# A change to a kernel

A Trainium2 kernel in raw Bass. Each change is traced through the code before it is run; then its result is given, and at the end why.

## The inputs

From the reference program:

~~~python
kernel_name = 'mk_metaformer_d4_conv_nchw256_r4_b543c5'
~~~

The reference program's inputs, by name, type and shape:

~~~text
x: float32 [8, 64, 32, 32]
L0_conv_bn_gamma: float32 [64]
L0_conv_bn_beta: float32 [64]
L0_conv_wk: float32 [64, 64]
L0_conv_bk: float32 [64]
L0_conv_wq: float32 [64, 64]
L0_conv_bq: float32 [64]
L0_conv_wv: float32 [64, 64]
L0_conv_bv: float32 [64]
L0_conv_w_fc1: float32 [2, 2]
L0_conv_b_fc1: float32 [2]
L0_conv_w_fc2: float32 [2, 2]
L0_conv_b_fc2: float32 [2]
L0_conv_w_se: float32 [2]
L0_conv_b_se: float32 []
L0_conv_w_rep: float32 [64, 64]
L0_conv_b_rep: float32 [64]
L0_ffn_gate_w: float32 [64, 16]
L0_ffn_gate_b: float32 [16]
L0_ffn_w1: float32 [16, 64, 128]
L0_ffn_w2: float32 [16, 64, 128]
L0_ffn_w3: float32 [16, 128, 64]
L1_conv_w1: float32 [16, 64]
L1_conv_w2: float32 [64, 16]
L1_conv_w_exp: float32 [8, 16]
L1_conv_weight: float32 [8, 64, 64, 3, 3]
L1_ffn_Wg: float32 [64, 8]
L1_ffn_bg: float32 [8]
L1_ffn_W1: float32 [8, 64, 256]
L1_ffn_b1: float32 [8, 256]
L1_ffn_W2: float32 [8, 256, 64]
L1_ffn_b2: float32 [8, 64]
L2_conv_conv_w: float32 [16, 64]
L2_conv_conv_b: float32 [16]
L2_conv_conv_k_w: float32 []
L2_conv_conv_k_b: float32 []
L2_conv_conv_k2_w: float32 []
L2_conv_conv_k2_b: float32 []
L2_conv_conv_kernel_w: float32 [25]
L2_conv_conv_kernel_b: float32 [25]
L2_conv_conv_kernel2_w: float32 [9]
L2_conv_conv_kernel2_b: float32 [9]
L2_conv_fuse_w: float32 [32, 16]
L2_conv_fuse_b: float32 [32]
L2_conv_adap_b: float32 [16]
L2_conv_atrous_b: float32 [16]
L2_ffn_Wg: float32 [64, 8]
L2_ffn_bg: float32 [8]
L2_ffn_W1: float32 [8, 64, 256]
L2_ffn_b1: float32 [8, 256]
L2_ffn_W2: float32 [8, 256, 64]
L2_ffn_b2: float32 [8, 64]
L3_conv_offset_w: float32 [18, 64, 3, 3]
L3_conv_offset_b: float32 [18]
L3_conv_deform_w: float32 [64, 64, 3, 3]
L3_conv_gn_gamma: float32 [64]
L3_conv_gn_beta: float32 [64]
L3_ffn_gate_w: float32 [64, 16]
L3_ffn_gate_b: float32 [16]
L3_ffn_w1: float32 [16, 64, 128]
L3_ffn_w2: float32 [16, 64, 128]
L3_ffn_w3: float32 [16, 128, 64]
~~~

## The kernel

This version passes the check below. Parts that the changes do not touch are left out, as marked.

~~~python
from contextlib import ExitStack
import numpy as np
import concourse.bass as bass
from concourse import mybir
ALU = mybir.AluOpType
ACT = mybir.ActivationFunctionType
F32 = mybir.dt.float32
F32R = mybir.dt.float32r
AX = mybir.AxisListType
P = 128
B, C, H, W = 8, 64, 32, 32
HALVES = 2
IMAGES = B // HALVES
PIX = H * W
N = IMAGES * PIX
TILES = N // P
BANK = 512
# ... lines 18 to 25 left out
CHUNK = 256
CHUNKS = N // CHUNK
SLOTS = HALVES * CHUNK // P
LOW_GATES = 32
GATE_ROWS = LOW_GATES + 16
LOWEST = -3.0e38
LN_TILES = 4
def spread(ap, axis, count):
    shape = list(ap.shape)
    shape.insert(axis, count)
    return ap.unsqueeze(axis).broadcast_to(shape)
def layer_norm(k, turn, eps, loads, router=None):
    nc, x, xn = k.nc, k.x, k.xn
    WIDE = LN_TILES * P
    STEPS = N // WIDE
    ROWS = LN_TILES * HALVES
    t = turn * STEPS
    s, g = k.ln, k.gt
    with ExitStack() as ctx:
        def sb(name, shape):
            return ctx.enter_context(nc.sbuf_tensor(f"ln{turn}_{name}", shape, F32))
        def ps(name, shape):
            return ctx.enter_context(nc.psum_tensor(f"ln{turn}_{name}", shape, F32))
# ... lines 49 to 54 left out
        if router:
            top_two, w = router
            raw = ps("raw", [P, TILES, HALVES * top_two.experts])
# ... lines 58 to 65 left out
        def cols(i):
            return slice(i * WIDE, (i + 1) * WIDE)
        def staggered(*stages):
            for n in range(STEPS + len(stages) - 1):
                for behind, stage in enumerate(stages):
                    if 0 <= n - behind < STEPS:
                        stage(n - behind)
        @block.tensor
        def _(pe):
# ... lines 75 to 99 left out
            def route(i):
                if i == 0:
                    pe.wait_ge(w.loaded, w.all)
# ... lines 103 to 108 left out
            staggered(means, variances, scales, *([route] if router else []))
# ... lines 110 to 112 left out
        def _(act):
            def squares(i):
                act.wait_ge(s.mean, t + i + 1)
                act.copy(xn[:, cols(i)], mean[:, i % 2, :]).then_inc(s.centred, 1)
# ... lines 117 to 119 left out
            def deviations(i):
                act.wait_ge(s.var, t + i + 1)
                if i >= 2:
                    act.wait_ge(s.scale, t + i - 1)
                act.activation(dev[:, i % 2, :], var[:, i % 2, 0:P], ACT.Sqrt,
                               bias=k.eps[eps][0:ROWS]).then_inc(s.dev, 1)
            def highs(i):
                act.wait_ge(s.normed, t + i + 1)
# ... lines 128 to 135 stand in the diff
        def _(dve):
            def scales(i):
                dve.wait_ge(s.dev, t + i + 1)
                if i >= 2:
                    dve.wait_ge(s.wide, t + i - 1)
                dve.reciprocal(scale[:, i % 2, :], dev[:, i % 2, :]).then_inc(s.scale, 1)
            def norm(i):
# ... lines 143 to 146 left out
            def lows(i):
                for h in range(HALVES):
                    half, other = slice(h * C, (h + 1) * C), slice((1 - h) * C, (2 - h) * C)
                    dve.wait_ge(g.high, (k.mixtures * STEPS + i) * HALVES + h + 1)
                    dve.tensor_tensor(k.parts[other, h, cols(i)], xn[half, cols(i)],
                                      k.parts[half, h, cols(i)].bitcast(F32), ALU.subtract)
            if router:
                staggered(scales, norm, lows)
                dve.wait_ge(g.logits, (k.mixtures + 1) * STEPS)
                dve.tensor_tensor(top_two.logits[:],
                                  raw[:].rearrange("p t (h e) -> p (t h) e", e=top_two.experts),
                                  spread(w.router_bias[:], 1, HALVES * TILES), ALU.add)
            else:
                staggered(scales, norm)
        if router:
            @block.gpsimd
# ... lines 163 to 188 stand in the diff
    STEPS = 17
    def __init__(self, k, ctx, m):
        def sb(name, *shape):
            return ctx.enter_context(k.nc.sbuf_tensor(f"gt{k.mixtures}_{name}", [P, *shape], F32))
        E, T = m.experts, HALVES * TILES
        self.k, self.experts = k, E
        self.logits = sb("logits", T, E)
        self.gate = k.gate[:, 0:T * E].rearrange("p (t e) -> p t e", e=E)
        self.equal, self.rank = sb("equal", T, E), sb("rank", T, E)
# ... lines 198 to 200 left out
        self.step = k.mixtures * self.PARTS * self.STEPS
    def turn(self, part):
        return self.k.mixtures * self.PARTS + part + 1
    def tiles(self, part):
        start, end = ((0,) + self.TILES)[part:part + 2]
        return slice(start, end), end - start
# ... lines 207 to 210 left out
    def find(self, dve, part, i):
        own, T = self.tiles(part)
        E, logits, best, equal = self.experts, self.logits[:, own, :], self.best[i][:, 0:T], self.equal[:, 0:T, :]
        self.done(dve, dve.tensor_reduce(best, logits, AX.X, ALU.max))
        self.done(dve, dve.tensor_tensor(equal, logits, spread(best, 2, E), ALU.is_equal))
        self.done(dve, dve.tensor_tensor(self.rank[:, 0:T, :], equal, spread(self.k.countdown[:, 0:E], 1, T),
                                         ALU.mult))
    def mark(self, dve, part, i):
        own, T = self.tiles(part)
        logits, hot, rank, place = self.logits[:, own, :], self.one_hot[i][:, 0:T, :], self.rank[:, 0:T, :], self.place[:, 0:T]
        self.done(dve, dve.tensor_reduce(place, rank, AX.X, ALU.max))
        self.done(dve, dve.tensor_tensor(hot, rank, spread(place, 2, self.experts), ALU.is_equal))
        if i == 0:
            self.done(dve, dve.scalar_tensor_tensor(out=logits, in0=hot, scalar=LOWEST, in1=logits,
                                                    op0=ALU.mult, op1=ALU.add))
        else:
            dve.tensor_tensor(self.small[:, 0, 0:T], self.best[1][:, 0:T], self.best[0][:, 0:T],
                              ALU.subtract).then_inc(self.k.gt.gap, 1)
    def exponential(self, act, part):
        act.wait_ge(self.k.gt.gap, self.turn(part))
        T = self.tiles(part)[1]
        act.activation(self.small[:, 1, 0:T], self.small[:, 0, 0:T], ACT.Exp).then_inc(self.k.gt.exp, 1)
    def share(self, dve, part):
        T = self.tiles(part)[1]
        exp, second, total = (self.small[:, i, 0:T] for i in (1, 2, 3))
        dve.wait_ge(self.k.gt.exp, self.turn(part))
        self.done(dve, dve.tensor_scalar(second, exp, 1.0, None, ALU.add))
        self.done(dve, dve.reciprocal(total, second))
        self.done(dve, dve.tensor_tensor(second, exp, total, ALU.mult))
        self.done(dve, dve.tensor_tensor(self.equal[:, 0:T, :], self.one_hot[0][:, 0:T, :],
                                         spread(total, 2, self.experts), ALU.mult))
    def gates(self, dve, part):
        own, T = self.tiles(part)
        self.done(dve, dve.tensor_tensor(self.rank[:, 0:T, :], self.one_hot[1][:, 0:T, :],
                                         spread(self.small[:, 2, 0:T], 2, self.experts), ALU.mult))
        self.done(dve, dve.tensor_tensor(self.gate[:, own, :], self.equal[:, 0:T, :], self.rank[:, 0:T, :], ALU.add))
def mixture(k, turn, m, w, swiglu, top_two, last_layer):
    nc, x = k.nc, k.x
    E = m.experts
    COLS = HALVES * CHUNK
    F = m.hidden // P
    RING = 4
    LAG = 3
    ACTS = 1 if swiglu else F
    PACE = 2 * E // 7
    REST = slice(COLS // 2, COLS)
    split = ((0, slice(0, COLS)),) if swiglu else ((0, slice(0, REST.start)), (1, slice(0, COLS)))
    s = k.mx
    eb, rb, hb, gb, cb, db = (k.mx_base[n] for n in ("expert", "gelu", "swiglu", "tile", "step", "picked"))
    with ExitStack() as ctx:
        def sb(name, shape, dt=F32):
            return ctx.enter_context(nc.sbuf_tensor(f"mx{turn}_{name}", shape, dt))
        def ps(name, shape):
            return ctx.enter_context(nc.psum_tensor(f"mx{turn}_{name}", shape, F32))
# ... lines 265 to 271 stand in the diff
        turned = ps("turned", [E, COLS])
        block = ctx.enter_context(nc.Block())
        def loop(eng, step):
            step(0, 0, None)
            step(1, 1, 0)
            with eng.Fori(1, CHUNKS // 2, 1) as pair:
                step(2 * pair, 0, 2 * pair - 1)
                step(2 * pair + 1, 1, 2 * pair)
        def follows(n, count):
            return not (isinstance(n, int) and n < count)
        @block.tensor
        def _(pe):
            def first_layer(i, e):
                n = i * E + e
                tokens = k.parts[:, :, bass.ds(i * CHUNK, CHUNK)]
                for f in range(2):
                    if follows(n, 2):
                        if swiglu and f == 1:
                            pe.wait_ge(s.hidden, hb + n - 1)
                        else:
                            pe.wait_ge(s.act, gb + (n - 2) * ACTS + f + 1)
                    place = slice((e * 2 + f) * P, (e * 2 + f + 1) * P)
                    pe.matmul(first[:, e % 2, f, :], w.high[:, place], tokens, start=True, stop=False)
                    pe.matmul(first[:, e % 2, f, :], w.low[:, place], tokens,
                              start=False, stop=True).then_inc(s.first, 1)
# ... lines 297 to 308 stand in the diff
                pe.wait_ge(s.low, eb + n + 1)
                if not swiglu:
                    pe.wait_ge(s.low_rest, rb + n + 1)
                if e == 0 and follows(i, 2):
                    pe.wait_ge(s.added, cb + i - 1)
                for f in range(F):
                    for part in (high, low):
                        last = pe.matmul(out[:, bank, :], w.second_parts[:, e * F + f, :],
                                         part[:, e % RING, f, :], start=(e == 0 and f == 0 and part is high),
                                         stop=(e == E - 1 and f == F - 1 and part is low))
                last.then_inc(s.second, 1)
# ... lines 320 to 326 stand in the diff
                                        own_gates[:, q, :], k.identity[:])
                last.then_inc(s.gates_turned, 1)
            def step(i, bank, before):
                for e in range(E):
                    first_layer(i, e)
                    spread_gates(i, e, bank)
                    if e >= LAG:
# ... lines 334 to 340 stand in the diff
            for e in range(E - LAG, E):
                second_layer(CHUNKS - 1, e, 1)
        @block.scalar
        def _(act):
            def activate(i, e):
                n = i * E + e
                for f in range(ACTS):
                    act.wait_ge(s.first, 2 * eb + 2 * n + f + 1)
                    if follows(n, RING) and f == 0:
                        act.wait_ge(s.low, eb + n - RING + 1)
                        if not swiglu:
                            act.wait_ge(s.low_rest, rb + n - RING + 1)
                    if swiglu:
                        ins = act.activation(hidden[:, e % RING, f, :], first[:, e % 2, f, :], ACT.Silu)
                    else:
                        ins = act.activation(hidden[:, e % RING, f, :], first[:, e % 2, f, :], ACT.Gelu,
                                             bias=w.bias1[:, e * F + f:e * F + f + 1])
                    ins.then_inc(s.act, 1)
            def split_high(i, e):
                n = i * E + e
                for f, cols in split:
                    if swiglu:
                        act.wait_ge(s.hidden, hb + n + 1)
                    else:
                        act.wait_ge(s.gated, gb + n * F + f + 1)
# ... lines 366 to 376 stand in the diff
                    activate(i, e)
                    if e > 0:
# ... lines 379 to 385 stand in the diff
        def _(dve):
            def multiply(i, e):
                n = i * E + e
                dve.wait_ge(s.spread, eb + n + 1)
                for f in range(F):
                    own = hidden[:, e % RING, f, :]
                    dve.wait_ge(s.act, gb + n * ACTS + f + 1)
                    dve.tensor_tensor(own, spread_gate[:], own, ALU.mult).then_inc(s.gated, 1)
                if swiglu:
                    dve.wait_ge(s.first, 2 * eb + 2 * n + 2)
                    dve.wait_ge(s.gated, gb + n + 1)
                    dve.tensor_tensor(own, first[:, e % 2, 1, :], own, ALU.mult).then_inc(s.hidden, 1)
            def split_rest(i, e):
# ... lines 399 to 401 left out
                if follows(n, RING):
                    dve.wait_ge(s.second, eb + n - RING + 1)
                dve.tensor_copy(high[:, e % RING, 0, REST], own).then_inc(s.high_rest, 1)
                dve.wait_ge(s.high_rest, rb + n + 1)
                dve.tensor_tensor(low[:, e % RING, 0, REST], own, high[:, e % RING, 0, REST].bitcast(F32),
                                  ALU.subtract).then_inc(s.low_rest, 1)
            def pick_gates(i):
                if follows(i, 1):
                    dve.wait_ge(s.gates_turned, db + i)
# ... lines 411 to 419 stand in the diff
                            dve.wait_ge(s.added_high, HALVES * (cb + i) + h + 1)
                        ins = dve.tensor_tensor(place, place, out[part * C:(part + 1) * C, bank,
# ... lines 422 to 428 stand in the diff
                if n == 2 * PACE:
                    top_two.mark(dve, 1, 0)
                if n == 3 * PACE:
                    top_two.find(dve, 1, 1)
                if n == 4 * PACE:
                    top_two.mark(dve, 1, 1)
                if n == 5 * PACE:
                    top_two.share(dve, 1)
# ... lines 437 to 453 stand in the diff
            dve.memset(k.gate[:, HALVES * TILES * E:(HALVES * TILES + SLOTS) * E], 0.0)
            for i in range(2):
                top_two.find(dve, 0, i)
                top_two.mark(dve, 0, i)
# ... lines 458 to 465 stand in the diff
                n = i * E + e
                for f, cols in split:
                    pool.wait_ge(s.high, gb + n * F + f + 1)
                    last = pool.tensor_tensor(low[:, e % RING, f, cols], hidden[:, e % RING, f, cols],
                                              high[:, e % RING, f, cols].bitcast(F32), ALU.subtract)
                last.then_inc(s.low, 1)
            def step(i, bank, before):
# ... lines 473 to 475 left out
        if last_layer:
            @block.sync
            def _(sp):
                for j in range(IMAGES):
                    sp.wait_ge(s.added, cb + (j + 1) * PIX // CHUNK)
                    store_image(k, sp, j)
                sp.wait_ge(k.stored, 16 * HALVES * IMAGES)
    k.mx_base["expert"] += E * CHUNKS
    k.mx_base["gelu"] += 0 if swiglu else E * CHUNKS
    k.mx_base["swiglu"] += E * CHUNKS if swiglu else 0
    k.mx_base["tile"] += E * CHUNKS * F
    k.mx_base["step"] += CHUNKS
    k.mx_base["picked"] += CHUNKS + 1
def conv0(k, layer, turn):
# ... lines 490 to 492 left out
    GROUPS = TILES // GROUP
    with ExitStack() as ctx:
        def sb(name, shape):
            return ctx.enter_context(nc.sbuf_tensor("c0_" + name, shape, F32))
# ... lines 497 to 505 left out
        qv = sb("qv", [P, TILES, 2 * P])
        key_t = sb("key_t", [P, TILES, P])
        query = sb("query", [P, N])
        key_max, key_sum, key_scale = sb("key_max", [P, IMAGES]), sb("key_sum", [P, IMAGES]), sb("key_scale", [P, IMAGES])
        q_max, q_sum = sb("q_max", [P, TILES, QUADS]), sb("q_sum", [P, TILES, QUADS])
# ... lines 511 to 515 left out
        ps = ctx.enter_context(nc.psum_tensor("c0_ps", [P, 8, BANK], F32))
# ... lines 517 to 521 left out
        def _(pe):
# ... lines 523 to 535 left out
            for g in range(2 * GROUPS):
# ... lines 537 to 540 left out
                if g >= 2:
                    pe.wait_ge(s.turned, g - 1)
# ... lines 543 to 547 left out
                if g == GROUPS + 1:
                    pe.wait_ge(s.turned, GROUPS)
# ... lines 550 to 579 left out
            pe.wait_ge(s.turned, 2 * GROUPS)
            for c in range(N // BANK):
                if c >= 2:
                    pe.wait_ge(s.added, c - 1)
# ... lines 584 to 586 left out
        def _(act):
# ... lines 588 to 599 left out
            for g in range(2 * GROUPS):
# ... lines 601 to 603 left out
                act.copy(to, ps[:, 6 + g % 2, :]).then_inc(s.turned, 1)
# ... lines 605 to 607 left out
        def _(dve):
# ... lines 609 to 618 left out
            for g in range(GROUPS):
                dve.wait_ge(s.qv_ps, g + 1)
                b = 2 + 2 * (g % 2)
                dve.tensor_tensor(qv[:, g * GROUP:(g + 1) * GROUP, :],
                                  ps[:, b:b + 2, :].rearrange("p b (t c) -> p (b t) c", t=2),
                                  spread(bqv[:], 1, GROUP), ALU.add).then_inc(s.qv, 1)
            for r in range(4):
                dve.wait_ge(s.qv, 2 * (r + 1))
                done(dve.tensor_reduce(q_max[:, r * 8:(r + 1) * 8, :], q_quarter(r), AX.X, ALU.max))
                dve.tensor_tensor(q_quarter(r), q_quarter(r), spread(q_max[:, r * 8:(r + 1) * 8, :], 3, HK),
                                  ALU.subtract).then_inc(s.q_shift, 1)
# ... lines 630 to 643 left out
            dve.tensor_reduce(rows[:], context[:], AX.X, ALU.add).then_inc(s.small, 1)
# ... lines 645 to 669 left out
            dve.tensor_copy(gate_row[:].rearrange("p (t c) -> p t c", c=HK),
                            spread(tiny[:, 1, 0:16], 2, HK)).then_inc(s.small, 1)
# ... lines 672 to 675 left out
            dve.tensor_scalar(context_t[:].rearrange("p j c -> p (j c)"), ps[0:HK, 2, :], b_se[0:HK], None,
                              ALU.add).then_inc(s.small, 1)
# ... lines 678 to 683 left out
            for c in range(N // BANK):
                dve.wait_ge(s.out_ps, c + 1)
                place = x[:, c * BANK:(c + 1) * BANK]
                dve.scalar_tensor_tensor(out=place, in0=ps[:, 6 + c % 2, :], scalar=b_rep, in1=place,
                                         op0=ALU.add, op1=ALU.add).then_inc(s.added, 1)
    return turn + 1
def batch_norm(k, halves, gamma, beta):
    nc, xn, s = k.nc, k.xn, k.bn
    with ExitStack() as ctx:
# ... lines 693 to 695 left out
        ps = ctx.enter_context(nc.psum_tensor("bn_ps", [P, 2], F32))
# ... lines 697 to 708 left out
        def _(dve):
# ... lines 710 to 720 left out
            dve.scalar_tensor_tensor(out=own[:, 1:2], in0=own[:, 2:3], scalar=own[:, 2:3], in1=own[:, 3:4],
                                     op0=ALU.mult, op1=ALU.add).then_inc(s.own, 1)
            dve.wait_ge(s.both, 1)
            done(dve.tensor_copy(both[:, 0:2], ps[:]))
            dve.scalar_tensor_tensor(out=both[:, 2:3], in0=both[:, 0:1], scalar=both[:, 0:1], in1=both[:, 1:2],
                                     op0=ALU.mult, op1=ALU.subtract).then_inc(s.neg_var, 1)
# ... lines 727 to 732 left out
def conv1(k, layer, turn):
# ... lines 734 to 737 left out
    PAD = W + 2
# ... lines 739 to 741 left out
    with ExitStack() as ctx:
        def sb(name, shape):
            return ctx.enter_context(nc.sbuf_tensor("c1_" + name, shape, F32))
# ... lines 745 to 756 left out
        ps = ctx.enter_context(nc.psum_tensor("c1_ps", [P, RING, BANK], F32))
# ... lines 758 to 767 left out
        def _(act):
            act.wait_ge(s.cleared, 1)
            for j in range(IMAGES):
                act.copy(padded[:, j, 1:1 + H, 1:1 + W], image[:, j]).then_inc(s.padded, 1)
# ... lines 772 to 777 left out
        def _(pe):
# ... lines 779 to 784 left out
            for c in range(2 * IMAGES):
# ... lines 786 to 788 left out
                if c >= RING:
                    pe.wait_ge(s.added, c - RING + 1)
# ... lines 791 to 796 left out
        def _(dve):
# ... lines 798 to 805 left out
            dve.tensor_reduce(total[:], cells[:].rearrange("p (j c) -> p j c", c=CELLS), AX.X,
                              ALU.add).then_inc(s.total, 1)
# ... lines 808 to 830 left out
            for c in range(2 * IMAGES):
                dve.wait_ge(s.out_ps, c + 1)
                place = x[:, c * BANK:(c + 1) * BANK]
                dve.tensor_tensor(place, place, ps[:, c % RING, :], ALU.add).then_inc(s.added, 1)
    return turn + 1
def conv2(k, layer, turn):
    nc, x, xn, s = k.nc, k.x, k.xn, k.c2
    K, TAPS, A, ATAPS = 5, 25, 3, 9
    PAD = W + 4
    Q = HALVES * CM
    HALF = H // 2
    with ExitStack() as ctx:
        def sb(name, shape):
            return ctx.enter_context(nc.sbuf_tensor("c2_" + name, shape, F32))
# ... lines 845 to 859 left out
        def _(pe):
# ... lines 861 to 872 left out
            for c in range(2 * IMAGES):
                j, y = c // 2, (c % 2) * HALF
                q = slice(j * Q, (j + 1) * Q)
                if c >= 2:
                    pe.wait_ge(s.added, c - 1)
# ... lines 878 to 905 left out
        def _(pool):
# ... lines 907 to 909 left out
            for t in range(1, ATAPS):
                pool.wait_ge(s.product, t + 1)
                pool.wait_ge(s.far, t)
                pool.tensor_tensor(far[:], far[:], product[:, t % 2], ALU.add).then_inc(s.far, 1)
        @block.vector
        def _(dve):
# ... lines 916 to 920 left out
            dve.tensor_reduce(total[:], xn[:].rearrange("p (j n) -> p j n", n=PIX), AX.X,
                              ALU.add).then_inc(s.total, 1)
# ... lines 923 to 942 left out
            for c in range(2 * IMAGES):
                dve.wait_ge(s.out_ps, c + 1)
                place = x[:, c * BANK:(c + 1) * BANK]
                dve.scalar_tensor_tensor(out=place, in0=out_ps[:, c % 2, :], scalar=fuse_b, in1=place,
                                         op0=ALU.add, op1=ALU.add).then_inc(s.added, 1)
# ... lines 948 to 950 left out
QTILES = PIX // P
REACH = 2
XTILES = QTILES + 1
TAP_GROUP = 3
def conv3(k, layer, turn):
    nc, x, xn, s = k.nc, k.x, k.xn, k.c3
    GN = 2
    PAD = W + 2
    HALF = H // 2
    with ExitStack() as ctx:
        def sb(name, shape, dt=F32):
            return ctx.enter_context(nc.sbuf_tensor("c3_" + name, shape, dt))
# ... lines 963 to 991 left out
def offsets(k, PAD, HALF, w_off, off_b, coords, flag):
# ... lines 993 to 996 left out
    with ExitStack() as ctx:
        high, low = (ctx.enter_context(nc.sbuf_tensor(f"c3_padded_{n}", [P, IMAGES, PAD, PAD], F32R))
# ... lines 999 to 1003 left out
        ps = ctx.enter_context(nc.psum_tensor("c3_off_ps", [P, 2, BANK], F32))
        turned = ctx.enter_context(nc.psum_tensor("c3_turned", [P, 4, BANK], F32))
# ... lines 1006 to 1011 left out
        def _(pool):
            pool.memset(w_parts[:, :, ROWS:LOW_ROW].bitcast(F32), 0.0).then_inc(s.filled, 1)
            for j in range(IMAGES):
                for part in (high, low):
                    pool.memset(part[:, j].bitcast(F32), 0.0).then_inc(s.cleared, 1)
        @block.scalar
        def _(act):
            act.wait_ge(k.fetched_sem, k.fetched)
            act.copy(w_parts[:, :, 0:ROWS], w_off[:]).then_inc(s.w_high, 1)
            for j in range(IMAGES):
                act.wait_ge(s.cleared, 2 * j + 2)
                act.copy(inner(high, j), image(j)).then_inc(s.high, 1)
# ... lines 1024 to 1028 left out
        def _(pe):
# ... lines 1030 to 1041 left out
            for t in range(TILES):
# ... lines 1043 to 1045 left out
                if t % PER_BANK == PER_BANK - 1:
                    last.then_inc(s.turned, 1)
# ... lines 1048 to 1050 left out
        def _(dve):
# ... lines 1052 to 1057 left out
            dve.wait_ge(s.w_high, 1)
            dve.tensor_tensor(w_parts[:, :, LOW_ROW:LOW_ROW + ROWS], w_off[:], w_parts[:, :, 0:ROWS].bitcast(F32),
                              ALU.subtract).then_inc(s.w_low, 1)
            for j in range(IMAGES):
                dve.wait_ge(s.high, j + 1)
                dve.tensor_tensor(inner(low, j), image(j), inner(high, j).bitcast(F32),
                                  ALU.subtract).then_inc(s.padded, 1)
            for c in range(N // BANK):
                dve.wait_ge(s.off_high, c + 1)
                own = off[:, c * BANK:(c + 1) * BANK]
                dve.tensor_tensor(own, own, ps[LOW_ROW:LOW_ROW + ROWS, c % 2, :], ALU.add).then_inc(s.off, 1)
            dve.wait_ge(s.turned, TILES // PER_BANK)
# ... lines 1070 to 1082 left out
def sample(k, name, s, blocks, w_deform, coords, base, ints, sums, flag):
    nc, xn = k.nc, k.xn
    items = [(ty, h, q0, q1) for ty in range(QTILES) for h in range(HALVES) for q0, q1 in blocks[ty]]
    first = [i == 0 or items[i - 1][:2] != it[:2] for i, it in enumerate(items)]
    last_of = [i + 1 == len(items) or items[i + 1][:2] != it[:2] for i, it in enumerate(items)]
    G = TAPS // TAP_GROUP
    ITEMS, STEPS, SUMS, VALUES = len(items), len(items) * G, HALVES * QTILES, XTILES * G
    VCOLS = TAP_GROUP * C
    RMAX = max(q1 - q0 + 1 for _, _, q0, q1 in items) * TILE_ROWS
    EDGE = REACH + 1
    assert ITEMS % 2 == 0 and STEPS % 2 == 0
    with ExitStack() as ctx:
        def sb(nm, shape, dt=F32):
            return ctx.enter_context(nc.sbuf_tensor(f"c3_{name}_{nm}", shape, dt))
# ... lines 1097 to 1101 left out
        weights = sb("weights", [P, 2, TAP_GROUP, RMAX * W])
        matrix = sb("matrix", [P, 2, TAP_GROUP, RMAX * W])
        turned = ctx.enter_context(nc.psum_tensor(f"c3_{name}_turned", [P, 2, TAP_GROUP, BANK], F32))
# ... lines 1105 to 1117 left out
        def _(pe):
# ... lines 1119 to 1127 left out
            def turn(j, n):
                q0, q1 = items[n // G][2:]
                pe.wait_ge(s.weights, 1 + j * STEPS + n + 1)
                pe.wait_ge(s.matrix, 1 + j * STEPS + max(n - 1, 0))
# ... lines 1132 to 1135 left out
                last.then_inc(s.turned, 1)
            def multiply(j, n):
                i, g = n // G, n % G
                ty, h, q0, q1 = items[i]
                pe.wait_ge(s.matrix, 1 + j * STEPS + n + 1)
# ... lines 1141 to 1160 left out
        def _(act):
            def body(j):
                act.wait_ge(s.used, 1 + j * STEPS)
                for v in range(VALUES):
                    q, g = v // G, v % G
                    act.wait_ge(s.values_ps, 1 + j * VALUES + v + 1)
                    act.copy(values[:, q, g, :], sum_ps[:, v % 2, 0:HALVES * VCOLS]).then_inc(s.values, 1)
                for n in range(STEPS):
                    q0, q1 = items[n // G][2:]
                    width = (q1 - q0 + 1) * P
                    act.wait_ge(s.turned, 1 + j * STEPS + n + 1)
                    act.wait_ge(s.used, 1 + j * STEPS + max(n - 1, 0))
                    act.copy(matrix[:, n % 2, :, 0:width], turned[:, n % 2, :, 0:width]).then_inc(s.matrix, 1)
            run(act, body)
        @block.gpsimd
        def _(pool):
            def body(j):
                pool.wait_ge(s.position, 1 + j + 1)
                for i, (ty, h, q0, q1) in enumerate(items):
# ... lines 1180 to 1185 left out
                    pool.tensor_tensor(dist[:, i % 2, :, W:W + rows], spread(own[:, :, 0], 2, rows),
                                       spread(ints[:, start:start + rows], 1, TAPS),
                                       ALU.subtract).then_inc(s.dist, 1)
            run(pool, body)
        @block.vector
        def _(dve):
            def body(j):
# ... lines 1193 to 1195 left out
                def negate(i):
                    dve.wait_ge(s.dist, 1 + j * ITEMS + i + 1)
                    dve.wait_ge(s.weights, 1 + j * STEPS + G * max(i - 1, 0))
# ... lines 1199 to 1201 left out
                def hat(i):
                    dve.wait_ge(s.hats, 1 + j * ITEMS + i + 1)
                    dve.tensor_scalar(hats[:, i % 2, :, 0:used(i)], hats[:, i % 2, :, 0:used(i)], 1.0, 0.0,
                                      ALU.add, ALU.max).then_inc(s.hatted, 1)
                def weigh(n):
# ... lines 1207 to 1210 left out
                    dve.wait_ge(s.turned, 1 + j * STEPS + max(n - 1, 0))
                    dve.tensor_tensor(
                        weights[:, n % 2, :, 0:rows * W].rearrange("p t (r c) -> p t r c", c=W),
                        spread(own[:, :, W:W + rows], 3, W), spread(own[:, :, 0:W], 2, rows),
                        ALU.mult).then_inc(s.weights, 1)
                def keep(i):
                    ty, h = items[i][:2]
                    dve.wait_ge(s.used, 1 + j * STEPS + (i + 1) * G)
# ... lines 1219 to 1222 left out
                    else:
                        dve.tensor_tensor(place, place, source, ALU.add).then_inc(s.summed, 1)
# ... lines 1225 to 1228 left out
                dve.tensor_tensor(position[:], coords[:, bass.ds(j * QTILES, QTILES), :],
                                  spread(base[:], 1, QTILES), ALU.add).then_inc(s.position, 1)
# ... lines 1231 to 1246 left out
def group_norm(k, sums, pairs, gamma, beta):
    nc, x, s = k.nc, k.x, k.c3
    STATS = PIX // BANK
    with ExitStack() as ctx:
        def sb(name, shape):
            return ctx.enter_context(nc.sbuf_tensor("gn_" + name, shape, F32))
        y = sb("y", [P, N])
        stats, own, group = sb("stats", [P, IMAGES * STATS, 6]), sb("own", [P, IMAGES, 4]), sb("group", [P, 7, IMAGES])
        ps = ctx.enter_context(nc.psum_tensor("gn_ps", [P, 2, BANK], F32))
# ... lines 1256 to 1269 left out
        def _(act):
            for g in range(N // BANK):
                act.wait_ge(s.y_ps, g + 1)
                act.copy(y[:, g * BANK:(g + 1) * BANK], ps[:, g % 2, :]).then_inc(s.y, 1)
# ... lines 1274 to 1280 left out
        def _(dve):
# ... lines 1282 to 1295 left out
            dve.tensor_tensor(own[:, :, 1], own[:, :, 1], own[:, :, 3], ALU.add).then_inc(s.own, 1)
# ... lines 1297 to 1299 left out
            dve.tensor_tensor(group[:, 2], group[:, 3], group[:, 1], ALU.subtract).then_inc(s.neg_var, 1)
# ... lines 1301 to 1304 left out
            dve.tensor_scalar(group[:, 6], group[:, 4], -1.0, beta, ALU.mult, ALU.add).then_inc(s.affine, 1)
            for j in range(IMAGES):
                dve.wait_ge(s.relu, j + 1)
                place = x[:, j * PIX:(j + 1) * PIX]
                dve.tensor_tensor(place, place, y[:, j * PIX:(j + 1) * PIX], ALU.add)
# ... lines 1310 to 1339 left out
def mixture_loads(k, layer):
    w, ins = k.w, k.ins
    swiglu = layer in (0, 3)
    m = SWIGLU if swiglu else GELU
    E = m.experts
    w.first = w.first_room[:, 0:2 * P * E]
    w.router = w.router_room[:, 0:HALVES * E]
    w.router_bias = w.router_bias_room[:, 0:E]
    copies = [(w.first[0:C], ins[f"f{layer}_first"]), (w.first[C:P], ins[f"f{layer}_first"]),
# ... lines 1349 to 1353 left out
    w.all += 16 * len(copies)
    return [(to, source, w.loaded) for to, source in copies]
def ffn(k, layer, turn, last_layer):
# ... lines 1357 to 1359 left out
    with ExitStack() as ctx:
        k.parts = ctx.enter_context(nc.sbuf_tensor(f"parts{layer}", [P, HALVES, N], F32R))
        w.high = ctx.enter_context(nc.sbuf_tensor(f"high{layer}", [P, 2 * P * m.experts], F32R))
        w.low = ctx.enter_context(nc.sbuf_tensor(f"low{layer}", [P, 2 * P * m.experts], F32R))
        tiles = m.experts * m.hidden // P
        w.second_parts = ctx.enter_context(nc.sbuf_tensor(f"second_parts{layer}", [P, tiles, 2 * C], F32R))
        w.bias2_parts = None if swiglu else ctx.enter_context(
            nc.sbuf_tensor(f"bias2_parts{layer}", [GATE_ROWS, 2 * C], F32R))
        top_two = TopTwo(k, ctx, m)
        layer_norm(k, turn, 1e-5, pending_loads(k), router=(top_two, w))
        mixture(k, k.mixtures, m, w, swiglu, top_two, last_layer)
        k.mixtures += 1
class Network:
    pass
class Weights:
    pass
# ... lines 1376 to 1379 left out
        self.squared = new("ln_squared")
        self.var = new("ln_var")
        self.dev = new("ln_dev")
        self.scale = new("ln_scale")
        self.wide = new("ln_wide")
        self.normed = new("ln_normed")
class GateSignals:
# ... lines 1387 to 1392 stand in the diff
        self.step = new("gt_step")
class MixtureSignals:
    def __init__(self, new):
        self.own_gates = new("mx_own_gates")
        self.gates_turned = new("mx_gates_turned")
        self.gate_high = new("mx_gate_high")
        self.gate_low = new("mx_gate_low")
        self.first = new("mx_first")
        self.spread = new("mx_spread")
# ... lines 1402 to 1404 left out
        self.high = new("mx_high")
        self.high_rest = new("mx_high_rest")
        self.low = new("mx_low")
# ... lines 1408 to 1410 left out
        self.added = new("mx_added")
# ... lines 1412 to 1418 left out
class Conv0Signals:
    def __init__(self, new):
# ... lines 1421 to 1430 left out
        self.turned = new("c0_turned")
# ... lines 1432 to 1436 left out
        self.added = new("c0_added")
        self.step = new("c0_step")
class Conv1Signals:
    def __init__(self, new):
# ... lines 1441 to 1449 left out
        self.added = new("c1_added")
        self.step = new("c1_step")
class Conv2Signals:
    def __init__(self, new):
# ... lines 1454 to 1464 left out
        self.added = new("c2_added")
        self.step = new("c2_step")
class Conv3Signals:
    def __init__(self, new):
# ... lines 1469 to 1471 left out
        self.w_high = new("c3_w_high")
        self.w_low = new("c3_w_low")
        self.high = new("c3_high")
# ... lines 1475 to 1477 left out
        self.turned = new("c3_turned")
# ... lines 1479 to 1490 left out
class SampleSignals:
    def __init__(self, new, name):
# ... lines 1493 to 1499 left out
        self.weights = new(f"{name}_weights")
        self.turned = new(f"{name}_turned")
# ... lines 1502 to 1504 left out
        self.all = [self.staged, self.position, self.values_ps, self.values, self.dist, self.hats, self.hatted, self.weights, self.turned, self.matrix, self.used, self.summed]
def build(nc, ins, out, plan):
    with ExitStack() as ctx:
        def sb(name, shape, dt=F32):
            return ctx.enter_context(nc.sbuf_tensor(name, shape, dt))
        def new(name):
            return ctx.enter_context(nc.semaphore(name))
        k = Network()
        k.nc, k.ins, k.out = nc, ins, out
        k.x = sb("x", [P, N])
        k.xn = sb("xn", [P, N])
        k.gate = sb("gate", [P, (HALVES * TILES + SLOTS) * SWIGLU.experts])
        k.selection = sb("selection", [GATE_ROWS, SWIGLU.experts * P], F32R)
# ... lines 1518 to 1537 left out
        k.w.loaded = ctx.enter_context(nc.semaphore("w_loaded"))
        k.w.all = 0
        k.mixtures = 0
# ... lines 1541 to 1563 left out
def lay_out(inputs):
# ... lines 1565 to 1621 left out
    for layer in (0, 3):
        p = f"L{layer}_ffn_"
        E = SWIGLU.experts
        first = np.stack([f(p + "w1"), f(p + "w2")], axis=1)
# ... lines 1626 to 1631 left out
        E = GELU.experts
# ... lines 1633 to 1647 left out
    ins = {name: nc.dram_tensor(f"in_{name}", a.shape, mybir.dt.from_np(a.dtype), kind="ExternalInput").ap()
           for name, a in arrays.items()}
# ... lines 1650 to 1653 left out
~~~

## The check

Each version is built for the chip and then run in the instruction-level simulator with its race detector on. The run must end, and the outputs must be finite and agree with the reference within bounds. A version can fail by a data race, a semaphore race, a deadlock, NaN or inf, wrong values, a read of memory that it has not written, or a refusal by the build. The simulator fills memory that was never written with NaN and refuses most reads of bytes that still belong to an earlier tile.

## Change 1, to the kernel above

~~~diff
--- before.py
+++ after.py
@@ -128,8 +128,14 @@
                 for h in range(HALVES):
                     half = slice(h * C, (h + 1) * C)
                     act.copy(k.parts[half, h, cols(i)], xn[half, cols(i)]).then_inc(g.high, 1)
+            def weights(i):
+                if i == 0:
+                    act.wait_ge(w.loaded, w.all)
+                size = w.first.shape[1]
+                piece = slice(i * size // STEPS, (i + 1) * size // STEPS)
+                act.copy(w.high[:, piece], w.first[:, piece]).then_inc(g.first_high, 1)
             if router:
-                staggered(squares, deviations, no_stage, highs)
+                staggered(squares, deviations, weights, highs)
             else:
                 staggered(squares, deviations)
         @block.vector
@@ -163,26 +169,26 @@
             def _(pool):
                 size = w.first.shape[1]
                 pool.wait_ge(w.loaded, w.all)
-                pool.tensor_copy(w.high[:, 0:size], w.first[:]).then_inc(g.w_high, 1)
-                pool.wait_ge(g.w_high, 2 * k.mixtures + 1)
-                pool.tensor_tensor(w.low[:, 0:size], w.first[:], w.high[:, 0:size].bitcast(F32), ALU.subtract)
                 second = w.second[:, 0:w.second_parts.shape[1] * C].rearrange("p (n c) -> p n c", c=C)
                 if w.bias2_parts is not None:
                     pool.tensor_copy(w.bias2_parts[:, 0:C], w.bias2[:])
                 pool.tensor_copy(w.second_parts[:, :, 0:C], second).then_inc(g.w_high, 1)
-                pool.wait_ge(g.w_high, 2 * k.mixtures + 2)
+                pool.wait_ge(g.w_high, k.mixtures + 1)
                 pool.tensor_tensor(w.second_parts[:, :, C:2 * C], second, w.second_parts[:, :, 0:C].bitcast(F32),
                                    ALU.subtract)
                 if w.bias2_parts is not None:
                     pool.tensor_tensor(w.bias2_parts[:, C:2 * C], w.bias2[:], w.bias2_parts[:, 0:C].bitcast(F32),
+                                       ALU.subtract)
+                for i in range(STEPS):
+                    pool.wait_ge(g.first_high, k.mixtures * STEPS + i + 1)
+                    piece = slice(i * size // STEPS, (i + 1) * size // STEPS)
+                    pool.tensor_tensor(w.low[:, piece], w.first[:, piece], w.high[:, piece].bitcast(F32),
                                        ALU.subtract)
                 if k.mixtures == 0:
                     E = SWIGLU.experts
                     pool.tensor_tensor(k.selection[:].rearrange("p (e c) -> p e c", c=P),
                                        spread(k.identity[0:GATE_ROWS, 0:E], 2, P),
                                        spread(k.identity[0:GATE_ROWS, LOW_GATES:LOW_GATES + E], 2, P), ALU.add)
-def no_stage(i):
-    pass
 class TopTwo:
     TILES = (2 * SLOTS, HALVES * TILES)
     PARTS = len(TILES)
@@ -265,7 +271,7 @@
         hidden = sb("hidden", [P, RING, F, COLS])
         high, low = sb("hidden_high", [P, RING, F, COLS], F32R), sb("hidden_low", [P, RING, F, COLS], F32R)
         own_gates = sb("own_gates", [P, SLOTS, E])
-        gate_parts = sb("gate_parts", [GATE_ROWS, COLS], F32R)
+        gate_parts = sb("gate_parts", [GATE_ROWS, 2, COLS], F32R)
         first = ps("first", [P, 2, 2, COLS])
         spread_gate = ps("spread_gate", [P, COLS])
         out = ps("out", [P, 2, COLS])
@@ -297,12 +303,12 @@
             def spread_gates(i, e, bank):
                 n = i * E + e
                 if e == 0:
-                    pe.wait_ge(s.gate_low, cb + i + 1)
+                    pe.wait_ge(s.gate_low, db + i + 1)
                 if follows(n, 1):
                     pe.wait_ge(s.gated, gb + n * F)
                 if e == E - 1 and not swiglu:
-                    pe.matmul(out[:, bank, :], w.bias2_parts[:], gate_parts[:], start=False, stop=False)
-                pe.matmul(spread_gate[:], k.selection[:, e * P:(e + 1) * P], gate_parts[:],
+                    pe.matmul(out[:, bank, :], w.bias2_parts[:], gate_parts[:, bank, :], start=False, stop=False)
+                pe.matmul(spread_gate[:], k.selection[:, e * P:(e + 1) * P], gate_parts[:, bank, :],
                           start=True, stop=True).then_inc(s.spread, 1)
             def second_layer(i, e, bank):
                 n = i * E + e
@@ -320,7 +326,7 @@
             def turn_gates(i):
                 pe.wait_ge(s.own_gates, db + i + 1)
                 if follows(i, 1):
-                    pe.wait_ge(s.gate_low, cb + i)
+                    pe.wait_ge(s.gate_low, db + i)
                 for q in range(SLOTS):
                     tile, half = q // HALVES, q % HALVES
                     last = pe.transpose(turned[:, half * CHUNK + tile * P:half * CHUNK + (tile + 1) * P],
@@ -334,7 +340,7 @@
                         second_layer(i, e - LAG, bank)
                     elif before is not None:
                         second_layer(before, E - LAG + e, 1 - bank)
-                    if e == E - 2:
+                    if e == E // 2 - 2:
                         turn_gates(i + 1)
             turn_gates(0)
             loop(pe, step)
@@ -366,11 +372,12 @@
                     if follows(n, RING) and f == 0:
                         act.wait_ge(s.second, eb + n - RING + 1)
                     act.copy(high[:, e % RING, f, cols], hidden[:, e % RING, f, cols]).then_inc(s.high, 1)
+            def high_gates(i, bank):
+                act.wait_ge(s.gates_turned, db + i + 1)
+                if follows(i, 2):
+                    act.wait_ge(s.spread, eb + (i - 1) * E)
+                act.copy(gate_parts[0:E, bank, :], turned[:]).then_inc(s.gate_high, 1)
             def step(i, bank, before):
-                act.wait_ge(s.gates_turned, db + i + 1)
-                if before is not None:
-                    act.wait_ge(s.spread, eb + i * E)
-                act.copy(gate_parts[0:E, :], turned[:]).then_inc(s.gate_high, 1)
                 for e in range(E):
                     if isinstance(i, int) and i * E + e == 5 * PACE - 1:
                         top_two.exponential(act, 1)
@@ -379,7 +386,10 @@
                         split_high(i, e - 1)
                     elif before is not None:
                         split_high(before, E - 1)
+                    if e == E // 2:
+                        high_gates(i + 1, 1 - bank)
             top_two.exponential(act, 0)
+            high_gates(0, 0)
             loop(act, step)
             split_high(CHUNKS - 1, E - 1)
         @block.vector
@@ -411,9 +421,9 @@
                 tiles = k.gate[:, bass.ds(i * SLOTS * E, SLOTS * E)]
                 dve.tensor_scalar(own_gates[:].rearrange("p t e -> p (t e)"), tiles, 1.0, None,
                                   ALU.mult).then_inc(s.own_gates, 1)
-            def add(i, bank):
+            def add(i, bank, parts):
                 dve.wait_ge(s.second, eb + (i + 1) * E)
-                for part in range(2):
+                for part in parts:
                     for h in range(HALVES):
                         place = x[h * C:(h + 1) * C, bass.ds(i * CHUNK, CHUNK)]
                         if part == 1:
@@ -422,7 +432,12 @@
                                                                   h * CHUNK:(h + 1) * CHUNK], ALU.add)
                         if part == 0:
                             ins.then_inc(s.added_high, 1)
-                ins.then_inc(s.added, 1)
+                        elif h == HALVES - 1:
+                            ins.then_inc(s.added, 1)
+            def low_gates(i, bank):
+                dve.wait_ge(s.gate_high, db + i + 1)
+                dve.tensor_tensor(gate_parts[LOW_GATES:LOW_GATES + E, bank, :], turned[:],
+                                  gate_parts[0:E, bank, :].bitcast(F32), ALU.subtract).then_inc(s.gate_low, 1)
             def other_gates(n):
                 if n == PACE:
                     top_two.find(dve, 1, 0)
@@ -437,17 +452,16 @@
                 if n == 6 * PACE:
                     top_two.gates(dve, 1)
             def step(i, bank, before):
-                dve.wait_ge(s.gate_high, cb + i + 1)
-                dve.tensor_tensor(gate_parts[LOW_GATES:LOW_GATES + E, :], turned[:],
-                                  gate_parts[0:E, :].bitcast(F32), ALU.subtract).then_inc(s.gate_low, 1)
                 for e in range(E):
                     multiply(i, e)
                     if not swiglu:
                         split_rest(i, e)
-                    if e == E - 3:
+                    if e == 0:
                         pick_gates(i + 1)
-                    if e == LAG + 1 and before is not None:
-                        add(before, 1 - bank)
+                    if e == E // 2 + 1:
+                        low_gates(i + 1, 1 - bank)
+                    if LAG <= e < LAG + 2 and before is not None:
+                        add(before, 1 - bank, [e - LAG])
                     if isinstance(i, int) and i < 2:
                         other_gates(i * E + e)
             dve.memset(gate_parts[:].bitcast(F32), 0.0)
@@ -458,8 +472,9 @@
             top_two.share(dve, 0)
             top_two.gates(dve, 0)
             pick_gates(0)
+            low_gates(0, 0)
             loop(dve, step)
-            add(CHUNKS - 1, 1)
+            add(CHUNKS - 1, 1, [0, 1])
         @block.gpsimd
         def _(pool):
             def split_low(i, e):
@@ -1387,6 +1402,7 @@
     def __init__(self, new):
         self.logits = new("gt_logits")
         self.high = new("gt_high")
+        self.first_high = new("gt_first_high")
         self.w_high = new("gt_w_high")
         self.gap = new("gt_gap")
         self.exp = new("gt_exp")
~~~

### Trace

1. The hunks, in order.
   - ScalarE norm stage: `weights(i)` copies a piece of `w.first` into `w.high` and increments the new `g.first_high`; it replaces `no_stage`.
   - GpSimd: the whole `w.high` copy goes, `w.low` is made per piece, and the `w_high` wait becomes `k.mixtures + 1`.
   - `gate_parts` becomes `[GATE_ROWS, 2, COLS]`.
   - TensorE `spread_gates` reads `gate_parts[:, bank, :]` and waits on `gate_low` at `db + i + 1`; `turn_gates` waits at `db + i` and moves from `e == E - 2` to `e == E // 2 - 2`.
   - ScalarE: `high_gates(i, bank)` moves to the step before, at `e == E // 2`, plus `high_gates(0, 0)`.
   - VectorE: `add` is split by part; `low_gates` is new at `e == E // 2 + 1`; `pick_gates(i + 1)` moves from `e == E - 3` to `e == 0`.
   - New semaphore `gt_first_high`.

2. Weight pieces. N = 4096 and WIDE = 512, so STEPS = 8. Each layer norm with a router increments `first_high` 8 times, and GpSimd waits for `k.mixtures * 8 + i + 1`. For mixture 0 the values are 1 to 8; for mixture 1, 9 to 16. `piece` is the same slice expression on both sides, and i = 7 ends at `size`. ScalarE waits on `w.loaded` at i = 0. `w.high` is made whole before `w.low` reads each piece, with the cross-engine wait in place. All operands are in SBUF, so no PSUM operand bars GpSimd here. `w_high` now rises once per mixture (`second_parts`), matching `k.mixtures + 1`.

3. Could the staggered stages make a cycle there? GpSimd waits only on ScalarE, and `weights` waits only on the loads, so none arises from these lines. The bodies of the left-out stages are not needed for this.

4. Counters in the mixture. CHUNKS = 16. `high_gates` and `low_gates` each run for i = 0 to 16, which is 17 increments, and `mx_base["picked"] += CHUNKS + 1` is 17. So `db` is the right base for `gate_high` and `gate_low`; `cb` would have been short by one per mixture.

5. `gate_parts` banks. `high_gates(i + 1, 1 - bank)` overwrites the bank read in step i - 1. It waits `s.spread >= eb + (i + 1 - 1) * E = eb + i * E`, so every spread of step i - 1 has completed. The bias matmul is issued before the last spread, and MATMULs complete in program order, as the Trainium skill states for TensorE. The low rows are written after `gate_high`, which follows that same wait. The reuse holds.

6. `turned`. `turn_gates(i + 1)` waits `gate_low >= db + i + 1`, reached when `low_gates(i)` is done; that itself waited for `high_gates(i)`. Both readers are finished before the overwrite. ScalarE and VectorE read the bank one after the other by `gate_high`.

7. Is there a deadlock in the new order? In step i VectorE runs `multiply(i, 0)`, then `pick_gates(i + 1)`, which waits `gates_turned >= db + i + 1`, met by `turn_gates(i)` in step i - 1. TensorE at `e == E // 2 - 2` waits `own_gates >= db + i + 2`, met by that pick. ScalarE at `E // 2` and VectorE at `E // 2 + 1` then follow. Spreads of step i + 1 need `gate_low db + i + 2`, met by step i. No circular wait shows.

8. `add`. Its wait is `eb + (before + 1) * E`. TensorE issues the last three second layers of `before` at e = 0, 1, 2, so e = LAG = 3 can proceed. The two parts run at e = 3 and 4, `added_high` rises twice per chunk, and `added` rises once, at `h == HALVES - 1` of part 1. This keeps the old totals.

9. Does the moved `pick_gates` still find its source written? It reads `k.gate[:, bass.ds(i * SLOTS * E, SLOTS * E)]`. SLOTS = 2 * 256 / 128 = 4. `TopTwo.TILES = (2 * SLOTS, HALVES * TILES) = (8, 64)`, so part 0 covers slots 0 to 7 and part 1 covers slots 8 to 63. Before the loop only `top_two.gates(dve, 0)` runs, filling chunks 0 and 1. The `memset` of `k.gate` fills only slots 64 to 67.

10. First trips. `pick_gates(0)` reads slots 0 to 3, filled. Step 0 at e = 0 calls `pick_gates(1)`: slots 4 to 7, filled. Step 1 at e = 0 calls `pick_gates(2)`: slots 8 to 11, part 1. That is item n = E.

11. When is part 1 written? `other_gates` calls `top_two.gates(dve, 1)` at n == 6 * PACE with PACE = 2 * E // 7. For E = 8, PACE = 2 and the write is at n = 12, while the read is at n = 8. For E = 16, it is 24 against 16. The kernel's lines that set the expert count are left out, but for E = 4, 5, 6 the value is 6, which is not below E, and in the same item `pick_gates` precedes `other_gates`. Larger E gives a still later write. So no usable E saves it. The old place, n = 2E - 3, was 13 for E = 8, just after 12.

12. Does a wait hold the pick back? Its only wait is `gates_turned >= db + 2`, which concerns `turn_gates(1)`, not the gates of part 1. Both accesses are on VectorE's in-order queue, so the read precedes the write on every schedule.

13. What do those bytes hold? `k.gate` is allocated once in `build`. In mixture 0 the printed writers of slots 8 to 63 are only `gates(dve, 1)`; an initialisation in the left-out lines cannot be seen. So the bytes are NaN fill. `tensor_scalar(..., 1.0, None, ALU.mult)` gives NaN in `own_gates`, then the transpose, `gate_parts`, the spread matmul, `multiply` and finally `x`. In later mixtures the slots would hold the previous layer's gates, merely wrong.

14. Weighing. Weight pieces, bank reuse, counters and waits close. The early pick of chunk 2 is certain in the first mixture: gates that do not exist yet are consumed. The simulator supplies NaN for them, so the forecast is NaN on the way, in `own_gates` of chunk 2. A report as a read of unwritten memory is the near alternative, and wrong values would follow only if a left-out line had filled `k.gate`.

Verdict before the run: it produces NaN or inf (chance of passing: 3 in 100).

### Result

The version read memory that it had not written, or went out of bounds.

~~~text
RuntimeError: Attempt to read data for sbuf tensor gate (id: 8) accessed memory that's uninitialized
~~~

## Trying a fix

Steps 9 to 12 found it: the message's `gate` is `k.gate`, read by `pick_gates(2)` at slots 8 to 11 before part 1 is written. `turn_gates(2)` needs that pick early, so part 0 must cover three chunks, slots 0 to 11, before the loop.

~~~diff
--- before.py
+++ after.py
@@ -191,5 +191,5 @@
                                        spread(k.identity[0:GATE_ROWS, LOW_GATES:LOW_GATES + E], 2, P), ALU.add)
 class TopTwo:
-    TILES = (2 * SLOTS, HALVES * TILES)
+    TILES = (3 * SLOTS, HALVES * TILES)
     PARTS = len(TILES)
     STEPS = 17
~~~

Part 0 now fills slots 0 to 11 before the loop, so `pick_gates(2)` reads written gates. `pick_gates(3)` comes at n = 2E, after part 1 at 6 * PACE, which is at most 12E/7. Part sizes become 12 and 52, likely within scratch sized for 64; the 17 steps per part stay. The remaining risk is a scratch tensor sized otherwise in left-out lines, or a fault in the moved gate stages that the first read hid. Both look small. Chance of passing: 90 in 100.

The patched version passed the check.

The run confirms the cure, off the chip: slots 8 to 11 are written before the pick, and no later fault showed. The gates of chunk 2 are now made before the loop instead of inside it. "must cover three chunks" is too strong: part 1 could also run earlier, with a smaller `PACE` and the place of `exponential` adapted (not run). The scratch was no real risk: `equal` and `rank` are printed with room for 64, and the scratch whose allocation is left out is sliced `0:T`, which already held the 56 slots of the old part 1.

## Why change 1 failed

The rule comes from the code: the slots of a chunk have to be written before `pick_gates` copies them, and on one in-order queue the write therefore has to stand earlier in the program; no wait in front of the pick can bring a later write before it. The old place, n = 2E - 3, protected the earlier kernel: 13 against 12 for E = 8, 29 against 24 for E = 16. By the code, a chip would put stale bytes through `own_gates` into chunk 2 and so into `x` (not run).

The trace in hindsight. The cause was right, but the form was not: NaN on the way was forecast, while the run stopped at the read itself. Steps 9 to 12 decided it, and their slots and counts hold.

Step 14 is false in "The simulator supplies NaN for them": the read was refused as uninitialized, so no NaN went on into `own_gates`. Step 13's chain of NaN to `x` therefore did not occur in the simulator.

The result settles step 13's doubt about an initialisation in left-out lines: the bytes read were not all written. Step 13's remark on later mixtures is not run. The kernel's lines that set the expert count stayed unprinted, and it was covered by trying values.

Step 3 is false in "GpSimd waits only on ScalarE": the printed lines also wait on the loads through `w.loaded` and on its own `g.w_high`. Step 2 overstates that `w.high` is "made whole": the wait before piece i covers only the pieces up to i, which is all that piece reads. Neither slip changes its step's conclusion. The patched version's pass supports the closed checks on weights, banks, waits and `add`, though none was tested alone.

To carry over. When a prefetch is moved earlier in a software pipeline, find the item at which each piece of its source is produced and compare it with the first new read, at the first chunk beyond what the prologue fills.
